# A change to a kernel

A Trainium2 kernel in Tile for eight cores. Each change is traced through the code before it is run; then its result is given, and at the end why.

## The inputs

From the reference program:

~~~python
kernel_name = 'mk_macaron_d1_jaxref_r8_08ded8'
~~~

The reference program's inputs, by name, type and shape, before any split over the cores:

~~~text
L0_attn_x: bfloat16 [8, 512, 256]
L0_attn_w_q: bfloat16 [256, 2048]
L0_attn_w_kv: bfloat16 [256, 1024]
L0_attn_w_dense: bfloat16 [2048, 256]
L0_ffn_sim_matrix: bfloat16 [256, 16]
L0_ffn_gates: bfloat16 [16]
L0_ffn_q_proj: bfloat16 [16, 256, 128]
L0_ffn_k_proj: bfloat16 [16, 256, 128]
L0_ffn_v_proj: bfloat16 [16, 256, 128]
L0_ffn_o_proj: bfloat16 [16, 128, 256]
~~~

## The kernel

This version passes the check below.

~~~python
from concourse import mybir, bass
from concourse.libnrt import PhysicalAddress, get_dma_mask_from_physical, logical_to_physical_core_id
F32 = mybir.dt.float32
BF = mybir.dt.bfloat16
FP16 = mybir.dt.float16
FR = mybir.dt.float32r
A = mybir.ActivationFunctionType
OP = mybir.AluOpType
AX = mybir.AxisListType
P = 128
T = 4
C = 256
E = 16
H = 128
S = 512
GROUPS = 4
HPG = 4
HEADS = 16
EPS = 1e-5
SCALE = 128.0 ** -0.5
NEG = -1.0e30
NX = 6
POOL_E = ((1, 2, 4, 6, 8, 10, 13, 15), (1, 3, 5, 7, 9, 12, 14), (1, 3, 5, 7, 10, 12), (1, 3, 5, 7, 10, 12))
LN2 = 0.6931471805599453
def input_shard_spec():
    return {"L0_attn_x": (("core_a", "core_b", "hbm"), None, None)}
def kernel(tc, ins, outs):
    nc = tc.nc
    x_in = ins["L0_attn_x"]
    out = outs[0]
    with tc.sbuf_pool(name="const", bufs=1) as cp, tc.sbuf_pool(name="work", bufs=1) as wp, tc.sbuf_pool(name="rot", bufs=2) as rp, tc.psum_pool(name="ps", bufs=1) as pp, tc.tile_pool(name="dr", bufs=1, space=bass.MemoryType.DRAM) as dp:
        TAGS = {"U": 2, "B": 2, "C": 2, "D": 2}
        def ps(shape=(P, 512), dt=F32, name="ps", tag="C"):
            return pp.tile(list(shape), dt, name=name, tag=tag, bufs=TAGS[tag])
        x0 = cp.tile([P, T, C], BF, name="x0")
        nc.sync.dma_start(out=x0[:], in_=x_in[0].rearrange("(t p) c -> p t c", p=P))
        sim = cp.tile([P, 2, E], BF, name="sim")
        nc.scalar.dma_start(out=sim[:], in_=ins["L0_ffn_sim_matrix"][:, :].rearrange("(p t) e -> p t e", t=2))
        gat = cp.tile([P, E], BF, name="gat")
        nc.scalar.dma_start(out=gat[:], in_=ins["L0_ffn_gates"][:].partition_broadcast(P))
        W = cp.tile([P, 3, E, 2, H], BF, name="W", tag="sh")
        for c4 in range(4):
            for j, n in enumerate("qkv"):
                src = ins[f"L0_ffn_{n}_proj"][c4 * 4:(c4 + 1) * 4].rearrange("e (p t) h -> p e t h", t=2)
                nc.sync.dma_start(out=W[:, j, c4 * 4:(c4 + 1) * 4], in_=src)
        O = cp.tile([P, E, C], BF, name="O")
        nc.sync.dma_start(out=O[:], in_=ins["L0_ffn_o_proj"][:, :, :].rearrange("e h c -> h e c"))
        Wq = cp.tile([P, 2, HEADS * H], BF, name="Wq")
        nc.sync.dma_start(out=Wq[:], in_=ins["L0_attn_w_q"][:, :].rearrange("(p t) e -> p t e", t=2))
        Wkv = cp.tile([P, 2, 2 * GROUPS * H], BF, name="Wkv")
        nc.sync.dma_start(out=Wkv[:], in_=ins["L0_attn_w_kv"][:, :].rearrange("(p t) e -> p t e", t=2))
        Wd = cp.tile([P, HEADS, C], BF, name="Wd")
        nc.sync.dma_start(out=Wd[:], in_=ins["L0_attn_w_dense"][:, :].rearrange("(h d) c -> d h c", d=P))
        nc.scalar.preload_act_table_set("natural_log_exp_and_others")
        idf = cp.tile([P, P], F32, name="idf")
        nc.gpsimd.memset(idf[:], 0.0)
        nc.gpsimd.affine_select(idf[:], idf[:], pattern=[[1, P]], compare_op=OP.not_equal, fill=1.0, base=0, channel_multiplier=-1)
        idb = cp.tile([P, P], BF, name="idb")
        nc.gpsimd.tensor_copy(idb[:], idf[:])
        idh = cp.tile([P, P], FP16, name="idh")
        nc.gpsimd.tensor_copy(idh[:], idf[:])
        maskn = cp.tile([P, P], BF, name="maskn")
        nc.gpsimd.memset(maskn[:], 0.0)
        nc.gpsimd.affine_select(maskn[:], maskn[:], pattern=[[-1, P]], compare_op=OP.is_ge, fill=NEG, base=0, channel_multiplier=1)
        ones = cp.tile([P, P], F32, name="ones")
        nc.gpsimd.memset(ones[:], 1.0)
        oneb = cp.tile([P, 1], BF, name="oneb")
        nc.gpsimd.memset(oneb[:], 1.0)
        b10 = cp.tile([P, 1], F32, name="b10")
        nc.gpsimd.memset(b10[:], 10.0 * LN2)
        epsb = cp.tile([P, 1], F32, name="epsb")
        nc.gpsimd.memset(epsb[:], EPS)
        sel = cp.tile([E, 6, P], FP16, name="sel")
        nc.gpsimd.memset(sel[:], 0.0)
        nc.gpsimd.affine_select(sel[:], sel[:], pattern=[[-1, 6], [0, P]], compare_op=OP.not_equal, fill=1.0, base=0, channel_multiplier=1)
        def bc_t(ap, n):
            return ap.unsqueeze(1).to_broadcast([P, n, E])
        def bc_e(ap, n):
            return ap.unsqueeze(2).to_broadcast([P, n, E])
        def ln_moments(src, nm, tiles):
            n = len(tiles)
            mv = wp.tile([P, n, 2], F32, name=f"mv_{nm}")
            for k, i in enumerate(tiles):
                st = rp.tile([P, 6], F32, name=f"st_{nm}", tag="bnst", bufs=4)
                nc.vector.bn_stats(st[:], src[:, i, :])
                nc.vector.bn_aggr(mv[:, k, :], st[:])
            return mv
        def ln_scales(mv, nm, n):
            vv = wp.tile([P, 2, n], F32, name=f"vv_{nm}")
            nc.vector.tensor_scalar(vv[:, 0, :], mv[:, :, 1], EPS, None, OP.add)
            rv = wp.tile([P, n], F32, name=f"rv_{nm}")
            nc.vector.reciprocal(rv[:], vv[:, 0, :])
            nc.vector.scalar_tensor_tensor(rv[:], mv[:, :, 1], float(C), rv[:], OP.mult, OP.mult)
            nc.vector.tensor_scalar(vv[:, 1, :], rv[:], 1e-24, float(2.0 ** 50), OP.max, OP.mult)
            ee = wp.tile([P, 2, n], F32, name=f"ee_{nm}")
            nc.scalar.activation(ee[:], vv[:], A.Ln)
            nc.scalar.activation(ee[:], ee[:], A.Exp, scale=-0.5)
            return ee
        def route_steps(raw, mv, ee, nm, first, n):
            r2 = wp.tile([P, n, E], F32, name=f"r2_{nm}")
            if first:
                for i in range(n):
                    nc.vector.scalar_tensor_tensor(r2[:, i, :], simst[:, 1, :], mv[:, i, 0:1], raw[:, i, :], OP.mult, OP.subtract)
                nc.vector.tensor_tensor(r2[:], r2[:], bc_t(isim[:], n), OP.mult)
            else:
                nc.vector.scalar_tensor_tensor(r2[:], raw, -1.0, bc_t(isim[:], n), OP.mult, OP.mult)
            if nm == "a0":
                finish_sig()
            f = wp.tile([P, n], F32, name=f"f_{nm}")
            if first:
                nc.vector.scalar_tensor_tensor(f[:], ee[:, 1, :], -float(2.0 ** 25), ee[:, 0, :], OP.mult, OP.mult)
            else:
                nc.vector.tensor_scalar(f[:], ee[:, 1, :], -float(2.0 ** 25), None, OP.mult)
            L = wp.tile([P, n, E], F32, name=f"L_{nm}")
            for i in range(n):
                nc.vector.scalar_tensor_tensor(L[:, i, :], r2[:, i, :], f[:, i:i + 1], sig[:], OP.mult, OP.subtract)
            top = wp.tile([P, n, 8], F32, name=f"top_{nm}")
            for i in range(n):
                nc.vector.max(top[:, i, :], L[:, i, :])
            mp = wp.tile([P, n], F32, name=f"mp_{nm}")
            nc.vector.tensor_scalar(mp[:], top[:, :, 0], 0.0, None, OP.max)
            G = wp.tile([P, n, E], F32, name=f"G_{nm}")
            nc.vector.scalar_tensor_tensor(G[:], L[:], 0.0, bc_e(mp[:], n), OP.max, OP.subtract)
            w = wp.tile([P, n, E], F32, name=f"w_{nm}")
            nc.scalar.activation(w[:], G[:], A.Exp)
            yield
            ina = wp.tile([P, n], F32, name=f"ina_{nm}")
            nc.vector.tensor_scalar(ina[:], top[:, :, 0], 0.0, None, OP.is_le)
            fb = wp.tile([P, n, E], F32, name=f"fb_{nm}")
            nc.vector.memset(top[:, :, 2:8], 3.0e38)
            for i in range(n):
                nc.vector.match_replace(fb[:, i, :], in_to_replace=top[:, i, :], in_values=L[:, i, :], imm_value=1.0e38)
            nc.vector.scalar_tensor_tensor(fb[:], fb[:], 1.0e38, bc_e(ina[:], n), OP.is_equal, OP.mult)
            nc.vector.scalar_tensor_tensor(w[:], L[:], 0.0, w[:], OP.is_gt, OP.mult)
            nc.vector.tensor_tensor(w[:], w[:], fb[:], OP.max)
            rs = wp.tile([P, n], F32, name=f"rs_{nm}")
            nc.vector.tensor_reduce(rs[:], w[:], axis=AX.X, op=OP.add)
            nc.vector.reciprocal(rs[:], rs[:])
            yield w, rs
        x0T = wp.tile([P, 2, S], BF, name="x0T")
        raw1 = [None, None]
        def x0_turn(p, tag):
            pt = ps((P, 2, 2, P), BF, name="x0T_ps", tag=tag)
            for u in range(2):
                for t in range(2):
                    nc.tensor.transpose(pt[:, t, u, :], x0[:, 2 * p + u, t::2], idb[:])
            return pt
        def x0_copy(p, pt):
            nc.scalar.copy(x0T[:, :, p * 256:(p + 1) * 256], pt[:].rearrange("p t u k -> p t (u k)"))
        def x0_raw(p, tag):
            raw1[p] = r = ps((P, 2, E), F32, name="raw1", tag=tag)
            for u in range(2):
                i = 2 * p + u
                for t in range(2):
                    nc.tensor.matmul(r[:, u, :], lhsT=x0T[:, t, i * P:(i + 1) * P], rhs=sim[:, t, :], start=(t == 0), stop=(t == 1))
        ET = mybir.EngineType
        ms = tc.manual_schedule(engines={ET.PE, ET.Activation, ET.DVE})
        ms.__enter__()
        simf = cp.tile([P, 2, 2, E], F32, name="simf")
        nc.vector.tensor_tensor(simf[:, :, 0, :], sim[:], sim[:], OP.mult)
        nc.vector.tensor_copy(simf[:, :, 1, :], sim[:])
        pt0 = x0_turn(0, "C")
        cs_ps = ps(name="cs_ps", tag="D")
        for t in range(2):
            nc.tensor.matmul(cs_ps[:, 0:2 * E], lhsT=ones[:], rhs=simf[:, t].rearrange("p a e -> p (a e)"), start=(t == 0), stop=(t == 1))
        x0_copy(0, pt0)
        x0_raw(0, "C")
        pt1 = x0_turn(1, "D")
        mv0 = ln_moments(x0, "a0", (0, 1))
        simst = cp.tile([P, 2, E], F32, name="simst")
        nc.vector.tensor_scalar(simst[:, 0, :], cs_ps[:, 0:E], 1e-24, None, OP.max)
        nc.vector.tensor_copy(simst[:, 1, :], cs_ps[:, E:2 * E])
        isim = cp.tile([P, E], F32, name="isim")
        nc.scalar.activation(isim[:], simst[:, 0, :], A.Ln, scale=float(2.0 ** 20))
        nc.scalar.activation(isim[:], isim[:], A.Exp, scale=-0.5, bias=b10[:])
        sig = cp.tile([P, E], F32, name="sig")
        def scales0():
            ee = ln_scales(mv0, "a0", 2)
            nc.vector.tensor_scalar(sig[:], gat[:], -1.0, 80.0, OP.mult, OP.min)
            nc.scalar.activation(sig[:], sig[:], A.Exp)
            nc.scalar.copy(x0T[:, :, 256:512], pt1[:].rearrange("p t u k -> p t (u k)"))
            return ee
        def finish_sig():
            nc.vector.tensor_scalar(sig[:], sig[:], 1.0, None, OP.add)
            nc.vector.reciprocal(sig[:], sig[:])
        st1 = [(mv0, scales0()), None]
        wr1 = wp.tile([P, T, E], F32, name="wr1")
        wm1 = wp.tile([P, T, E], F32, name="wm1")
        wn1 = wp.tile([P, T, E], F32, name="wn1")
        def route1(p):
            mv, ee = st1[p]
            steps = route_steps(raw1[p][:], mv, ee, f"a{p}", True, 2)
            next(steps)
            yield
            w1, rs = next(steps)
            sl = slice(2 * p, 2 * p + 2)
            for u in range(2):
                nc.vector.tensor_scalar(wr1[:, 2 * p + u], w1[:, u], rs[:, u:u + 1], ee[:, 0, u:u + 1], OP.mult, OP.mult)
            yield
            nc.vector.scalar_tensor_tensor(wm1[:, sl], wr1[:, sl], -1.0, bc_e(mv[:, :, 0], 2), OP.mult, OP.mult)
            nc.vector.tensor_tensor(wn1[:, sl], w1[:], bc_e(rs[:], 2), OP.mult)
        ra = route1(0)
        next(ra)
        next(ra)
        csw_ps = ps(name="csw_ps")
        def csw_in(e4):
            for e in range(4 * e4, 4 * e4 + 4):
                for j in range(3):
                    for t in range(2):
                        nc.tensor.matmul(csw_ps[:, j * E + e:j * E + e + 1], lhsT=W[:, j, e, t, :], rhs=oneb[:], start=(t == 0), stop=(t == 1))
        f1 = wp.tile([P, 3072], F32, name="f1")
        acc = f1[:, 0:1536].rearrange("p (t c) -> p t c", t=T)
        accP = f1[:, 1536:3072].rearrange("p (t c) -> p t c", t=T)
        pool_first = [True] * T
        def qkv_unit(i, e, first):
            pt = ps((P, 3, H), F32, name="P_ps", tag="UBD"[e % 3] if i < 2 else "UB"[e % 2])
            for t in range(2):
                nc.tensor.matmul(pt[:], lhsT=x0T[:, t, i * P:(i + 1) * P], rhs=W[:, :, e, t, :], start=(t == 0), stop=(t == 1))
            pf = pt[:].rearrange("p j h -> p (j h)")
            ws = wr1[:, i, e:e + 1]
            if e in POOL_E[i]:
                if pool_first[i]:
                    nc.scalar.activation(accP[:, i, :], pf, A.Copy, scale=ws)
                    pool_first[i] = False
                else:
                    tmp = rp.tile([P, 3 * H], F32, name="tmpP", tag="tmpP", bufs=4)
                    nc.scalar.activation(tmp[:], pf, A.Copy, scale=ws)
                    nc.gpsimd.tensor_tensor(accP[:, i, :], accP[:, i, :], tmp[:], OP.add)
            elif first:
                nc.scalar.activation(acc[:, i, :], pf, A.Copy, scale=ws)
            else:
                nc.vector.scalar_tensor_tensor(acc[:, i, :], pf, ws, acc[:, i, :], OP.mult, OP.add)
        qT1 = wp.tile([P, S], F32, name="qT1")
        kT1 = wp.tile([P, S], F32, name="kT1")
        def mean_corr(i):
            cp_ = ps((P, 3 * H), F32, name="corr_ps", tag="CD"[i] if i < 2 else "U")
            nc.tensor.matmul(cp_[:], lhsT=wmT[:, i * P:(i + 1) * P], rhs=cswT[:], start=True, stop=True)
            return cp_
        def mean_first(p):
            for i in (2 * p, 2 * p + 1):
                nc.scalar.copy(accP[:, i, :], mean_corr(i)[:])
                pool_first[i] = False
        def qkv_finish(i):
            nc.vector.tensor_tensor(acc[:, i, :], accP[:, i, :], acc[:, i, :], OP.add)
            if i < 2:
                nc.vector.tensor_tensor(acc[:, i, :], mean_corr(i)[:], acc[:, i, :], OP.add)
            tp = ps((P, 2, P), F32, name="qkT_ps", tag="CD"[i] if i < 2 else "U")
            for j in range(2):
                nc.tensor.transpose(tp[:, j, :], acc[:, i, j * H:(j + 1) * H], idf[:])
            nc.scalar.copy(qT1[:, i * P:(i + 1) * P], tp[:, 0, :])
            nc.scalar.copy(kT1[:, i * P:(i + 1) * P], tp[:, 1, :])
        def softmax_rows(sc, L, pdst, nm, norm=True):
            mx = rp.tile([P, 1], F32, name=f"smx_{nm}", tag="smx", bufs=8)
            nc.vector.tensor_reduce(mx[:], sc[:, 0:L], axis=AX.X, op=OP.max)
            nc.vector.tensor_scalar(mx[:], mx[:], -SCALE, None, OP.mult)
            sm = rp.tile([P, 1], F32, name=f"ssm_{nm}", tag="ssm", bufs=8)
            nc.scalar.activation(pdst, sc[:, 0:L], A.Exp, bias=mx[:], scale=SCALE, accum_out=sm[:])
            nc.vector.reciprocal(sm[:], sm[:])
            if norm:
                nc.vector.tensor_scalar(pdst, pdst, sm[:], None, OP.mult)
            return sm
        aoT1 = wp.tile([P, S], FP16, name="aoT1")
        V1 = wp.tile([P, T, H], FP16, name="V1")
        rs1 = wp.tile([P, T], F32, name="rs1")
        def ffn1_attn(i):
            L = (i + 1) * P
            tag = "CD"[i] if i < 2 else "U"
            nc.vector.tensor_copy(V1[:, i, :], acc[:, i, 2 * H:3 * H])
            sc = ps(name="sc1", tag=tag)
            if i:
                nc.tensor.matmul(sc[:, 0:i * P], lhsT=qT1[:, i * P:(i + 1) * P], rhs=kT1[:, 0:i * P], start=True, stop=True)
            nc.tensor.matmul(sc[:, i * P:L], lhsT=qT1[:, i * P:(i + 1) * P], rhs=kT1[:, i * P:L], start=True, stop=False)
            nc.tensor.matmul(sc[:, i * P:L], lhsT=idb[:], rhs=maskn[:], start=False, stop=True)
            pr = rp.tile([P, S], FP16, name="pr1", tag="pr1", bufs=2)
            rs = softmax_rows(sc, L, pr[:, 0:L], "f1", norm=False)
            nc.vector.tensor_scalar(rs1[:, i:i + 1], rs[:], 0.5, None, OP.mult)
            yield
            ptp = ps((P, T, P), FP16, name="PT1_ps", tag=tag)
            for j in range(i + 1):
                nc.tensor.transpose(ptp[:, j, :], pr[:, j * P:(j + 1) * P], idh[:])
            pts = rp.tile([P, T, P], FP16, name="PT1", tag="PT1", bufs=2)
            nc.scalar.copy(pts[:, 0:i + 1, :], ptp[:, 0:i + 1, :])
            yield
            ao = ps((P, P), F32, name="ao1", tag=tag)
            for j in range(i + 1):
                nc.tensor.matmul(ao[:], lhsT=V1[:, j, :], rhs=pts[:, j, :], start=(j == 0), stop=(j == i))
            nc.scalar.copy(aoT1[:, i * P:(i + 1) * P], ao[:])
        x1 = wp.tile([P, T, C], F32, name="x1")
        wT = wp.tile([E, 4, 256], FP16, name="wT")
        wdr = [dp.tile([E, 256], FP16, name=f"wdr{k}") for k in range(4)]
        def spread(k, wsrc, tag, e0, eng):
            if k not in spreads:
                spreads[k] = wp.tile([P, E, 256], FP16, name=f"wbc{k}", tag=f"wbc{k % 2}")
            bc = spreads[k]
            wT_ps = ps((E, 256), F32, name="wT_ps", tag=tag)
            for u in range(2):
                nc.tensor.transpose(wT_ps[:, u * P:(u + 1) * P], wsrc[:, u, :], idf[:])
            (nc.vector.tensor_copy if k >= 2 else nc.scalar.copy)(wT[:, k, :], wT_ps[:])
            eng.dma_start(out=wdr[k][e0:E], in_=wT[e0:E, k, :])
            for ea, eb in ((e0, 6), (6, E)):
                if ea < eb:
                    eng.dma_start(out=bc[:, ea:eb], in_=wdr[k][ea:eb].partition_broadcast(P))
            for e in range(0, e0, 2):
                bp = ps((P, 2, 256), F32, name="wbc_ps", tag=tag)
                for u in range(2):
                    nc.tensor.matmul(bp[:, u, :], lhsT=sel[:, e + u, :], rhs=wT[:, k, :], start=True, stop=True)
                nc.scalar.copy(bc[:, e:e + 2, :], bp[:])
            return bc
        spreads = {}
        wbc1 = [None, None]
        def ffn1_o(i):
            op_ = ps((P, C), F32, name="o1_ps", tag="C" if i < 2 else "U")
            for q4 in range(4):
                wa = rp.tile([P, 4, P], FP16, name="wa1", tag="wa3", bufs=4)
                nc.vector.tensor_tensor(wa[:], aoT1[:, i * P:(i + 1) * P].unsqueeze(1).to_broadcast([P, 4, P]), wbc1[i // 2][:, 4 * q4:4 * q4 + 4, i % 2 * P:(i % 2 + 1) * P], OP.mult)
                for k in range(4):
                    e = 4 * q4 + k
                    nc.tensor.matmul(op_[:], lhsT=wa[:, k, :], rhs=O[:, e, :], start=(e == 0), stop=(e == E - 1))
                if q4 < 3:
                    yield
            nc.vector.scalar_tensor_tensor(x1[:, i, :], op_[:], rs1[:, i:i + 1], x0[:, i, :], OP.mult, OP.add)
            yield
        def g_qkv(p):
            for e in range(E):
                for i in (2 * p, 2 * p + 1):
                    qkv_unit(i, e, e == 0)
                    yield
        def g_chain(p):
            for i in (2 * p, 2 * p + 1):
                qkv_finish(i)
                yield
            if p == 0:
                for i in range(2):
                    for _ in ffn1_attn(i):
                        pass
                    yield
                return
            pair = [ffn1_attn(i) for i in (2, 3)]
            for _ in range(3):
                for a in pair:
                    next(a, None)
                yield
        def g_o(p):
            for i in (2 * p, 2 * p + 1):
                yield from ffn1_o(i)
        def run(*gens, drain=True):
            lists = [(g, n) for g, n in gens]
            total = max(n for _, n in lists)
            done = [0] * len(lists)
            for k in range(total):
                for q, (g, n) in enumerate(lists):
                    while done[q] * total < (k + 1) * n:
                        done[q] += 1
                        next(g, None)
            for g, _ in lists if drain else ():
                for _ in g:
                    pass
        def seq(*gens):
            for g in gens:
                yield from g
        wmT = wp.tile([E, S], FR, name="wmT")
        def wm_in(p):
            wmT_ps = ps((E, 2, P), F32, name="wmT_ps")
            for u in range(2):
                nc.tensor.transpose(wmT_ps[:, u, :], wm1[:, 2 * p + u, :], idf[:])
            nc.scalar.copy(wmT[:, p * 256:(p + 1) * 256], wmT_ps[:].rearrange("p u k -> p (u k)"))
        q0 = g_qkv(0)
        def units(n):
            for _ in range(n):
                next(q0)
        units(6)
        csw_in(0)
        x0_raw(1, "C")
        ms.__exit__(None, None, None)
        tc.no_sync_barrier()
        with tc.manual_schedule(engines={ET.PE}):
            units(2)
            mv1 = ln_moments(x0, "a1", (2, 3))
            st1[1] = (mv1, ln_scales(mv1, "a1", 2))
            units(4)
            rb = route1(1)
            next(rb)
            csw_in(1)
            units(2)
            next(rb)
            units(6)
            for r in (ra, rb):
                next(r, None)
            csw_in(2)
            units(2)
            wm_in(0)
            units(10)
            csw_in(3)
        csw = wp.tile([P, 3 * E], F32, name="csw")
        nc.scalar.copy(csw[:], csw_ps[:, 0:3 * E])
        cswT_ps = ps((E, 3 * H), F32, name="cswT_ps")
        for j in range(3):
            nc.tensor.transpose(cswT_ps[:, j * H:(j + 1) * H], csw[:, j * E:(j + 1) * E], idf[:])
        cswT = wp.tile([E, 3 * H], FR, name="cswT")
        nc.scalar.copy(cswT[:], cswT_ps[:])
        for p in range(2):
            wbc1[p] = spread(p, wn1[:, 2 * p:2 * p + 2], "C", 0, nc.sync)
        c0 = g_chain(0)
        next(c0)
        next(c0)
        wm_in(1)
        mean_first(1)
        q1 = g_qkv(1)
        run((c0, 2), (q1, 6), drain=False)
        run((q1, 12), (g_o(0), 8), drain=False)
        run((q1, 4), drain=False)
        xnT = wp.tile([P, 2, S], FP16, name="xnT")
        kT = wp.tile([P, GROUPS, S], FP16, name="kT")
        V = wp.tile([P, T, GROUPS, H + 1], FP16, name="V")
        nc.gpsimd.memset(V[:, :, :, H:H + 1], 1.0)
        ctxT = wp.tile([P, 2, HEADS, 256], FP16, name="ctxT")
        x2 = wp.tile([P, T, C], F32, name="x2")
        rsall = wp.tile([P, T, HEADS], F32, name="rsall")
        def attn_in(p, tag):
            tl = (2 * p, 2 * p + 1)
            mv2 = wp.tile([P, 2, 2], F32, name=f"mv_b{p}")
            rstd = wp.tile([P, 2], F32, name=f"rstd_b{p}")
            for u, i in enumerate(tl):
                st = rp.tile([P, 6], F32, name=f"st_b{p}", tag="bnst", bufs=4)
                nc.vector.bn_stats(st[:], x1[:, i, :])
                nc.vector.bn_aggr(mv2[:, u, :], st[:])
            nc.scalar.activation(rstd[:], mv2[:, :, 1], A.Ln, bias=epsb[:])
            nc.scalar.activation(rstd[:], rstd[:], A.Exp, scale=-0.5)
            pt = ps((P, 2, 2, P), FP16, name="xnT_ps", tag=tag)
            for u, i in enumerate(tl):
                xn = rp.tile([P, C], FP16, name="xn2", tag="xn2", bufs=2)
                nc.vector.tensor_scalar(xn[:], x1[:, i, :], mv2[:, u, 0:1], rstd[:, u:u + 1], OP.subtract, OP.mult)
                for t in range(2):
                    nc.tensor.transpose(pt[:, t, u, :], xn[:, t::2], idh[:])
            sl = slice(p * 256, (p + 1) * 256)
            nc.scalar.copy(xnT[:, :, sl], pt[:].rearrange("p t u k -> p t (u k)"))
            for g2 in range(GROUPS // 2):
                pt = ps((P, 2, 256), F32, name="k_ps", tag=tag)
                for u in range(2):
                    g = 2 * g2 + u
                    for t in range(2):
                        nc.tensor.matmul(pt[:, u, :], lhsT=Wkv[:, t, g * H:(g + 1) * H], rhs=xnT[:, t, sl], start=(t == 0), stop=(t == 1))
                nc.scalar.copy(kT[:, 2 * g2:2 * g2 + 2, sl], pt[:])
                yield
            for i in tl:
                pt = ps((P, GROUPS, H), F32, name="v_ps", tag=tag)
                for t in range(2):
                    nc.tensor.matmul(pt[:], lhsT=xnT[:, t, i * P:(i + 1) * P], rhs=Wkv[:, t, GROUPS * H:2 * GROUPS * H], start=(t == 0), stop=(t == 1))
                nc.vector.tensor_copy(V[:, i, :, 0:H], pt[:])
        class Heads:
            def __init__(self, p, h0):
                self.p, self.h0, self.g = p, h0, h0 // HPG
                self.sl = slice(p * 256, (p + 1) * 256)
            def q(self):
                qp = ps((P, 2, 256), F32, name="q_ps", tag="D")
                for u in range(2):
                    h = self.h0 + u
                    for t in range(2):
                        nc.tensor.matmul(qp[:, u, :], lhsT=Wq[:, t, h * H:(h + 1) * H], rhs=xnT[:, t, self.sl], start=(t == 0), stop=(t == 1))
                self.qh = rp.tile([P, 2, 256], FP16, name="qh", tag="qh", bufs=3)
                (nc.vector.tensor_copy if self.p else nc.scalar.copy)(self.qh[:], qp[:])
            def scores(self):
                nj = 2 * self.p + 2
                self.PT = PT = rp.tile([P, 4, 2, 256], FP16, name="PT", tag="PT", bufs=3)
                for j in range(nj):
                    sc = ps((P, 2, 256), F32, name="sc", tag="BBDB"[j] if self.p else "B")
                    q0 = 0 if j < nj - 1 else P
                    for u in range(2):
                        nc.tensor.matmul(sc[:, u, q0:], lhsT=kT[:, self.g, j * P:(j + 1) * P], rhs=self.qh[:, u, q0:], start=True, stop=True)
                    nc.scalar.activation(PT[:, j, :, q0:], sc[:, :, q0:], A.Exp, scale=SCALE)
                    if j >= nj - 2:
                        nc.gpsimd.affine_select(PT[:, j, :, q0:q0 + P], PT[:, j, :, q0:q0 + P], pattern=[[0, 2], [1, P]], compare_op=OP.is_ge, fill=0.0, base=0, channel_multiplier=-1)
            def av(self):
                h0 = self.h0
                self.ctx = rp.tile([P, 2, 2, H], FP16, name="ctx", tag="ctx", bufs=4)
                for u2 in range(2):
                    i = 2 * self.p + u2
                    av = ps((P, 2, H + 1), F32, name="av_ps", tag="C")
                    for u in range(2):
                        for j in range(i + 1):
                            nc.tensor.matmul(av[:, u, :], lhsT=self.PT[:, j, u, u2 * P:(u2 + 1) * P], rhs=V[:, j, self.g, :], start=(j == 0), stop=(j == i))
                    rs = rsall[:, i, h0:h0 + 2]
                    nc.vector.reciprocal(rs, av[:, :, H])
                    nc.vector.tensor_tensor(self.ctx[:, :, u2, :], av[:, :, 0:H], rs.unsqueeze(2).to_broadcast([P, 2, H]), OP.mult)
            def out(self):
                if self.p == 0 or self.h0 < HEADS - 4:
                    nc.sync.dma_start_transpose(out=ctxT[:, self.p, self.h0:self.h0 + 2, :].rearrange("d u (a k) -> d (u a) k", a=2), in_=self.ctx[:].rearrange("k u a d -> k (u a d)"))
                    return
                tp = ps((P, 2, 2, P), FP16, name="ctxT_ps", tag="D")
                for u2 in range(2):
                    for u in range(2):
                        nc.tensor.transpose(tp[:, u, u2, :], self.ctx[:, u, u2, :], idh[:])
                dst = ctxT[:, self.p, self.h0:self.h0 + 2, :]
                src = tp[:].rearrange("p u a k -> p u (a k)")
                nc.vector.tensor_copy(dst, src)
        def g_heads(p):
            hs = [Heads(p, h0) for h0 in range(0, HEADS, 2)]
            n = len(hs)
            for k in range(n + 3):
                if k < n:
                    hs[k].q()
                if 0 <= k - 1 < n:
                    hs[k - 1].scores()
                if 0 <= k - 2 < n:
                    hs[k - 2].av()
                if 0 <= k - 3 < n:
                    hs[k - 3].out()
                yield
        def dense_mm(i, tag="U", heads=range(HEADS), pt=None):
            if pt is None:
                pt = ps((P, C), F32, name="d_ps", tag=tag)
            for h in heads:
                nc.tensor.matmul(pt[:], lhsT=ctxT[:, i // 2, h, i % 2 * P:(i % 2 + 1) * P], rhs=Wd[:, h, :], start=(h == 0), stop=(h == HEADS - 1))
            return pt
        def dense_add(i, pt):
            nc.vector.tensor_tensor(x2[:, i, :], pt[:], x1[:, i, :], OP.add)
        def dense(i):
            dense_add(i, dense_mm(i))
        xhT = wp.tile([P, 2, S], FP16, name="xhT")
        xlT = wp.tile([P, 2, S], FP16, name="xlT")
        wbc = [None, None]
        def ffn2_route(p):
            tl = (2 * p, 2 * p + 1)
            mv3 = ln_moments(x2, f"c{p}", tl)
            ee3 = ln_scales(mv3, f"c{p}", 2)
            raw3 = ps((P, 2, E), F32, name="raw3", tag="U")
            pts = [ps((P, 2, 2, P), FP16, name="xhT_ps", tag="U"), ps((P, 2, 2, P), FP16, name="xlT_ps", tag="U")]
            sl = slice(p * 256, (p + 1) * 256)
            for u, i in enumerate(tl):
                xf = rp.tile([P, C], F32, name="xf3", tag="xf3", bufs=2)
                nc.vector.tensor_scalar(xf[:], x2[:, i, :], mv3[:, u, 0:1], ee3[:, 0, u:u + 1], OP.subtract, OP.mult)
                xh = rp.tile([P, C], FP16, name="xh3", tag="xh3", bufs=2)
                nc.scalar.copy(xh[:], xf[:])
                xl = rp.tile([P, C], FP16, name="xl3", tag="xl3", bufs=2)
                nc.vector.tensor_tensor(xl[:], xf[:], xh[:], OP.subtract)
                for t in range(2):
                    nc.tensor.transpose(pts[0][:, t, u, :], xh[:, t::2], idh[:])
                    nc.tensor.transpose(pts[1][:, t, u, :], xl[:, t::2], idh[:])
            nc.scalar.copy(xhT[:, :, sl], pts[0][:].rearrange("p t u k -> p t (u k)"))
            nc.vector.tensor_copy(xlT[:, :, sl], pts[1][:].rearrange("p t u k -> p t (u k)"))
            for u, i in enumerate(tl):
                n = 0
                for src in (xhT, xlT):
                    for t in range(2):
                        nc.tensor.matmul(raw3[:, u, :], lhsT=src[:, t, i * P:(i + 1) * P], rhs=sim[:, t, :], start=(n == 0), stop=(n == 3))
                        n += 1
            w3, rs3 = list(route_steps(raw3[:], mv3, ee3, f"c{p}", False, 2))[-1]
            nc.vector.tensor_tensor(w3[:], w3[:], bc_e(rs3[:], 2), OP.mult)
            wbc[p] = spread(2 + p, w3, "U", 6 if p else 0, nc.scalar)
        qT3 = wp.tile([P, S], FR, name="qT3")
        kT3 = wp.tile([P, S], FR, name="kT3")
        V3 = wp.tile([P, T, H], FP16, name="V3")
        def x_tile(p, e):
            X = rp.tile([P, 2, 256], FP16, name="X3", tag="X3", bufs=NX)
            x_fill(X, p, e)
            return X
        def x_fill(X, p, e):
            nc.vector.tensor_tensor(X[:], xhT[:, :, p * 256:(p + 1) * 256], wbc[p][:, e, :].unsqueeze(1).to_broadcast([P, 2, 256]), OP.mult)
        def ffn2_qkv(p, pre=(), late=0):
            rest = []
            def v_mm(e, X):
                for t in range(2):
                    for u in range(2):
                        nc.tensor.matmul(vp[:, u, :], lhsT=X[:, t, u * P:(u + 1) * P], rhs=W[:, 2, e, t, :], start=e == 0 and t == 0 and u == 0, stop=e == E - 1 and t == 1, skip_group_check=True)
            sl = slice(p * 256, (p + 1) * 256)
            qk = ps((P, 2, 256), F32, name="qk3_ps", tag="D" if p == 0 else "B")
            vp = ps((P, 2, H), F32, name="v3_ps", tag="D" if p == 0 else "B")
            for e in range(E):
                X = pre[e] if e < len(pre) else x_tile(p, e)
                for t in range(2):
                    st, sp = (e == 0 and t == 0), (e == E - 1 and t == 1)
                    for j in range(2):
                        nc.tensor.matmul(qk[:, j, :], lhsT=W[:, j, e, t, :], rhs=X[:, t, :], start=st and j == 0, stop=sp, skip_group_check=True)
                if e < E - late:
                    v_mm(e, X)
                else:
                    rest.append((e, X))
                yield
            nc.scalar.copy(qT3[:, sl], qk[:, 0, :])
            nc.vector.tensor_copy(kT3[:, sl], qk[:, 1, :])
            if late:
                yield
            for e, X in rest:
                v_mm(e, X)
            nc.scalar.copy(V3[:, 2 * p:2 * p + 2, :], vp[:])
            yield
        xo = wp.tile([P, T, C], BF, name="xo")
        def ffn2_out(i):
            p, u = i // 2, i % 2
            L = (i + 1) * P
            sc = ps(name="sc3")
            if i:
                nc.tensor.matmul(sc[:, 0:i * P], lhsT=qT3[:, i * P:(i + 1) * P], rhs=kT3[:, 0:i * P], start=True, stop=True)
            nc.tensor.matmul(sc[:, i * P:L], lhsT=qT3[:, i * P:(i + 1) * P], rhs=kT3[:, i * P:L], start=True, stop=False)
            nc.tensor.matmul(sc[:, i * P:L], lhsT=idb[:], rhs=maskn[:], start=False, stop=True)
            pr = rp.tile([P, S], FP16, name="pr3", tag="pr3", bufs=2)
            rs = softmax_rows(sc, L, pr[:, 0:L], "f3", norm=False)
            nc.vector.tensor_scalar(rs[:], rs[:], 0.5, None, OP.mult)
            yield
            ptp = ps((P, T, P), FP16, name="PT3_ps")
            for j in range(i + 1):
                nc.tensor.transpose(ptp[:, j, :], pr[:, j * P:(j + 1) * P], idh[:])
            pts = rp.tile([P, T, P], FP16, name="PT3", tag="PT3", bufs=2)
            nc.scalar.copy(pts[:, 0:i + 1, :], ptp[:, 0:i + 1, :])
            yield
            ao = ps((P, P), F32, name="ao3")
            for j in range(i + 1):
                nc.tensor.matmul(ao[:], lhsT=V3[:, j, :], rhs=pts[:, j, :], start=(j == 0), stop=(j == i))
            aoT = rp.tile([P, P], FP16, name="aoT3", tag="aoT3", bufs=2)
            nc.scalar.copy(aoT[:], ao[:])
            yield
            op_ = ps((P, C), F32, name="o3_ps", tag="U")
            for q4 in range(4):
                wa = rp.tile([P, 4, P], FP16, name="wa3", tag="wa3", bufs=4)
                nc.vector.tensor_tensor(wa[:], aoT[:].unsqueeze(1).to_broadcast([P, 4, P]), wbc[p][:, 4 * q4:4 * q4 + 4, u * P:(u + 1) * P], OP.mult)
                for k in range(4):
                    e = 4 * q4 + k
                    nc.tensor.matmul(op_[:], lhsT=wa[:, k, :], rhs=O[:, e, :], start=(e == 0), stop=(e == E - 1))
                if q4 == 1:
                    yield
            nc.vector.scalar_tensor_tensor(xo[:, i, :], op_[:], rs[:], x2[:, i, :], OP.mult, OP.add)
        def exact_attention():
            def head(g, hh):
                pt = ps(name="qx_ps")
                for t in range(2):
                    nc.tensor.matmul(pt[:], lhsT=Wq[:, t, bass.ds(g * (HPG * H) + hh * H, H)], rhs=xnT[:, t, :], start=(t == 0), stop=(t == 1))
                qh = rp.tile([P, 2, 256], FP16, name="qhx", tag="qh", bufs=3)
                qv = qh[:].rearrange("p a b -> p (a b)")
                nc.scalar.copy(qv, pt[:])
                for i in range(T):
                    L = (i + 1) * P
                    sc = ps(name="scx")
                    if i:
                        nc.tensor.matmul(sc[:, 0:i * P], lhsT=qv[:, i * P:(i + 1) * P], rhs=kT[:, bass.ds(g, 1), 0:i * P], start=True, stop=True)
                    nc.tensor.matmul(sc[:, i * P:L], lhsT=qv[:, i * P:(i + 1) * P], rhs=kT[:, bass.ds(g, 1), i * P:L], start=True, stop=False)
                    nc.tensor.matmul(sc[:, i * P:L], lhsT=idb[:], rhs=maskn[:], start=False, stop=True)
                    pr = rp.tile([P, S], FP16, name="prx", tag="pr3", bufs=2)
                    softmax_rows(sc, L, pr[:, 0:L], "x")
                    tp = ps((P, T, P), FP16, name="PTx_ps")
                    for j in range(i + 1):
                        nc.tensor.transpose(tp[:, j, :], pr[:, j * P:(j + 1) * P], idh[:])
                    pts = rp.tile([P, T, P], FP16, name="PTx", tag="PT3", bufs=2)
                    nc.scalar.copy(pts[:, 0:i + 1, :], tp[:, 0:i + 1, :])
                    ct = ps((P, P), F32, name="ctx_psx")
                    for j in range(i + 1):
                        nc.tensor.matmul(ct[:], lhsT=V[:, j, bass.ds(g, 1), 0:H], rhs=pts[:, j, :], start=(j == 0), stop=(j == i))
                    nc.vector.tensor_copy(ctxT[:, i // 2, bass.ds(g * HPG + hh, 1), i % 2 * P:(i % 2 + 1) * P], ct[:].unsqueeze(1))
            with tc.For_i(0, GROUPS) as g:
                with tc.For_i(0, HPG) as hh:
                    head(g, hh)
            with tc.For_i(0, 2) as p:
                with tc.For_i(0, 2) as u:
                    pt = ps((P, C), F32, name="dx_ps")
                    for h in range(HEADS):
                        nc.tensor.matmul(pt[:], lhsT=ctxT[:, bass.ds(p, 1), h, bass.ds(u * P, P)], rhs=Wd[:, h, :], start=(h == 0), stop=(h == HEADS - 1))
                    nc.vector.tensor_tensor(x2[:, bass.ds(2 * p + u, 1), :], pt[:].unsqueeze(1), x1[:, bass.ds(2 * p + u, 1), :], OP.add)
            ffn2_route(0)
            for e, X in enumerate(pre):
                x_fill(X, 0, e)
        a1 = wp.tile([P, T * HEADS], F32, name="rng1")
        a2 = wp.tile([P, 1], F32, name="rng2")
        fi = wp.tile([1, 1], mybir.dt.int32, name="rng")
        def range_rows():
            rv = rsall[:].rearrange("p t h -> p (t h)")
            nc.vector.tensor_scalar(a1[:], rv, 0.0, None, OP.is_gt)
            nc.vector.scalar_tensor_tensor(a1[:], rv, 256.0, a1[:], OP.is_le, OP.mult)
            nc.vector.tensor_reduce(a2[:], a1[:], axis=AX.X, op=OP.min)
        def range_count():
            fp = ps((1, 1), F32, name="rng_ps")
            nc.tensor.matmul(fp[:], lhsT=a2[:], rhs=ones[:, 0:1], start=True, stop=True)
            nc.vector.tensor_copy(fi[:], fp[:])
        def range_load():
            return nc.values_load(fi[0:1, 0:1], min_val=0, max_val=P)
        a0 = attn_in(0, "C")
        next(a0)
        run((q1, 10))
        c1 = g_chain(1)
        next(c1)
        next(c1)
        next(c1)
        next(c1)
        run((a0, 2))
        next(c1)
        g0 = g_heads(0)
        next(g0)
        run((g_o(1), 8), (g0, 3), drain=False)
        run((attn_in(1, "U"), 1))
        run((g0, 6))
        g1 = g_heads(1)
        next(g1)
        next(g1)
        dense(0)
        dense(1)
        ffn2_route(0)
        for _ in range(8):
            next(g1)
        with tc.block(), tc.manual_schedule(engines={ET.PE, ET.DVE}):
            early = range(HEADS - 2)
            d2 = dense_mm(2, "B", early)
            d3 = dense_mm(3, "B", early)
            range_rows()
            pre = [x_tile(0, e) for e in range(NX)]
            run((g1, 1))
            range_count()
            late = range(HEADS - 2, HEADS)
            dense_mm(2, "B", late, d2)
            dense_mm(3, "B", late, d3)
            good = range_load()
        with tc.If(good < P, preferred_fallthrough_block=True):
            exact_attention()
        dense_add(2, d2)
        dense_add(3, d3)
        q3 = ffn2_qkv(0, pre)
        for _ in range(NX):
            next(q3)
        ffn2_route(1)
        run((q3, 16 - NX))
        outs_ = [ffn2_out(i) for i in range(T)]
        def step(*tiles):
            for i in tiles:
                next(outs_[i], None)
                yield
        q3 = ffn2_qkv(1, late=4)
        first = step(0, 1, 0, 1, 0, 1)
        for k in range(E):
            next(q3)
            if k in (1, 3, 6, 8, 11, 13):
                next(first)
        next(q3)
        run((step(2, 3), 2))
        next(q3)
        run((step(0, 0, 2, 1, 3, 2, 1, 3, 2, 2, 3, 3), 12))
        every = cp.tile([P, T, 7, C], BF, name="every", tag="sh")
        with tc.collective(replica_groups=[list(range(8))], shared_outs=[every[:]], sems=T) as cc:
            recv = cc.sems
            for arm in tc.SwitchCoreId([ET.Pool, ET.SP], n=128):
                r = arm.logical % 8
                root = arm.logical - r
                if r == 0:
                    cc.wait_entry_barrier(synchronizes=[every[:]])
                    masks = [get_dma_mask_from_physical(logical_to_physical_core_id(root + k), logical_to_physical_core_id(root)) for k in range(1, 8)]
                    total = sum(bin(m).count("1") for m in masks)
                    for i in range(T):
                        nc.sync.dma_start(out=out[0, i * P:(i + 1) * P, :], in_=xo[:, i, :])
                        cc.wait_inc(recv[i], total, acquire=[every[:, i]])
                        nc.sync.dma_start(out=out[1:8, i * P:(i + 1) * P, :].rearrange("b p c -> p b c"), in_=every[:, i])
                else:
                    src = logical_to_physical_core_id(arm.logical)
                    dst = logical_to_physical_core_id(root)
                    pa = PhysicalAddress.from_phys(dst, node_id=arm.node_id_4)
                    for i in range(T):
                        cc.remote_dma(every[:, i, r - 1, :], xo[:, i, :], remote_sem=recv[i], pid=pa.pnc, routing_id=pa.rid, dma_engine_mask=get_dma_mask_from_physical(src, dst))
~~~

## The check

Each version is built for the chip and then run in the instruction-level simulator with its race detector on. The run must end, and the outputs must be finite and agree with the reference within bounds. A version can fail by a data race, a semaphore race, a deadlock, NaN or inf, wrong values, a read of memory that it has not written, or a refusal by the build. The simulator fills memory that was never written with NaN and refuses most reads of bytes that still belong to an earlier tile. Tile gives a tile its slot at its first write; tiles of one tag take their slots in the order in which the code first writes them, while other ready work may be reordered; a deadlock over slots is found when the kernel is built.

## Change 1, to the kernel above

~~~diff
--- before.py
+++ after.py
@@ -519,12 +519,12 @@
         xhT = wp.tile([P, 2, S], FP16, name="xhT")
         xlT = wp.tile([P, 2, S], FP16, name="xlT")
         wbc = [None, None]
-        def ffn2_route(p):
+        def ffn2_route(p, tag="U"):
             tl = (2 * p, 2 * p + 1)
             mv3 = ln_moments(x2, f"c{p}", tl)
             ee3 = ln_scales(mv3, f"c{p}", 2)
-            raw3 = ps((P, 2, E), F32, name="raw3", tag="U")
-            pts = [ps((P, 2, 2, P), FP16, name="xhT_ps", tag="U"), ps((P, 2, 2, P), FP16, name="xlT_ps", tag="U")]
+            raw3 = ps((P, 2, E), F32, name="raw3", tag=tag)
+            pts = [ps((P, 2, 2, P), FP16, name="xhT_ps", tag=tag), ps((P, 2, 2, P), FP16, name="xlT_ps", tag=tag)]
             sl = slice(p * 256, (p + 1) * 256)
             for u, i in enumerate(tl):
                 xf = rp.tile([P, C], F32, name="xf3", tag="xf3", bufs=2)
@@ -546,7 +546,7 @@
                         n += 1
             w3, rs3 = list(route_steps(raw3[:], mv3, ee3, f"c{p}", False, 2))[-1]
             nc.vector.tensor_tensor(w3[:], w3[:], bc_e(rs3[:], 2), OP.mult)
-            wbc[p] = spread(2 + p, w3, "U", 6 if p else 0, nc.scalar)
+            wbc[p] = spread(2 + p, w3, tag, 6 if p else 0, nc.scalar)
         qT3 = wp.tile([P, S], FR, name="qT3")
         kT3 = wp.tile([P, S], FR, name="kT3")
         V3 = wp.tile([P, T, H], FP16, name="V3")
@@ -654,7 +654,7 @@
                     for h in range(HEADS):
                         nc.tensor.matmul(pt[:], lhsT=ctxT[:, bass.ds(p, 1), h, bass.ds(u * P, P)], rhs=Wd[:, h, :], start=(h == 0), stop=(h == HEADS - 1))
                     nc.vector.tensor_tensor(x2[:, bass.ds(2 * p + u, 1), :], pt[:].unsqueeze(1), x1[:, bass.ds(2 * p + u, 1), :], OP.add)
-            ffn2_route(0)
+            ffn2_route(0, "D")
             for e, X in enumerate(pre):
                 x_fill(X, 0, e)
         a1 = wp.tile([P, T * HEADS], F32, name="rng1")
@@ -692,19 +692,25 @@
         dense(0)
         dense(1)
         ffn2_route(0)
-        for _ in range(8):
+        for _ in range(5):
             next(g1)
+        d2 = dense_mm(2, "U", range(4))
+        next(g1)
+        d3 = dense_mm(3, "U", range(4))
+        next(g1)
+        dense_mm(2, "U", range(4, 8), d2)
+        next(g1)
+        dense_mm(3, "U", range(4, 8), d3)
         with tc.block(), tc.manual_schedule(engines={ET.PE, ET.DVE}):
-            early = range(HEADS - 2)
-            d2 = dense_mm(2, "B", early)
-            d3 = dense_mm(3, "B", early)
+            dense_mm(2, "U", range(8, HEADS - 2), d2)
             range_rows()
-            pre = [x_tile(0, e) for e in range(NX)]
             run((g1, 1))
             range_count()
+            dense_mm(3, "U", range(8, HEADS - 2), d3)
+            pre = [x_tile(0, e) for e in range(NX)]
             late = range(HEADS - 2, HEADS)
-            dense_mm(2, "B", late, d2)
-            dense_mm(3, "B", late, d3)
+            dense_mm(2, "U", late, d2)
+            dense_mm(3, "U", late, d3)
             good = range_load()
         with tc.If(good < P, preferred_fallthrough_block=True):
             exact_attention()
~~~

### Trace

1. The hunks in order.
 - `ffn2_route(p, tag="U")`: the PSUM tag of `raw3`, the two `pts` tiles and `spread`'s `wT_ps` becomes a parameter.
 - `exact_attention`: calls `ffn2_route(0, "D")` in place of tag U.
 - Main line: eight `next(g1)` become 5+1+1+1, with `dense_mm` calls for heads 0–3 and 4–7 of tiles 2 and 3 placed between and after them, on tag U instead of B.
 - Block: `dense_mm(2, ..., range(8, 14), d2)` now precedes `range_rows()`. The d3 part and `pre` move behind `range_count()`, and the last two heads stay at the end. The name `early` is removed.

2. Parameter. `ffn2_route` has no other local called `tag`, and `route_steps` takes none. The calls `ffn2_route(0)` and `ffn2_route(1)` keep "U". `early` has no remaining use. `late` in the block and the `late` parameter of `ffn2_qkv` are separate names. `pre` is still bound before `exact_attention()` runs. Nothing is unbound.

3. Does each early `dense_mm` read heads already written? `g_heads(1)` has n = 8 and steps k = 0..10. At step k, `hs[k - 3].out()` writes heads 2(k-3) and 2(k-3)+1. The two `next(g1)` before `dense(0)` run k = 0 and 1.
 - Five more run k = 2..6, so `out` has covered hs[0]..hs[3], heads 0–7. `dense_mm(2, "U", range(4))` reads 0–3.
 - k = 7 completes heads 8 and 9; d3 reads 0–3.
 - k = 8 completes heads 10 and 11; d2 reads 4–7.
 - k = 9 completes heads 12 and 13; d3 reads 4–7.
 - In the block, range 8..13 is covered by k ≤ 9.
 - `run((g1, 1))` runs k = 10, which is only `hs[7].out()`, heads 14 and 15; the `late` calls come after it.
 Every read follows its writer in code order. The heads below 12 arrive by `dma_start_transpose`, whose completion is a tracked dependency like any other write of `ctxT`.

4. Are the accumulations complete? d2 takes heads 0–3, 4–7, 8–13, 14–15; d3 takes the same four ranges. Each head appears once. `start=(h == 0)` fires in the first piece only and `stop=(h == HEADS - 1)` in the last. The pieces write the same tile, so they remain in sequence on TensorE.

5. Can another `start` clear the bits of an open group? The Trainium skill's page on PSUM says that a first matmul clears `has_written` over the whole 2 KiB bank in the quadrants it writes. A d tile is `(P, C)` F32, 1 KiB, padded to a bank of its own, so d2 and d3 hold the two U banks. Other groups issued meanwhile are `q_ps` (D), `sc` (B and D), `av_ps` (C), `ctxT_ps` (D) and `rng_ps` (C). None lies in a U bank, so neither partial sum loses its bits, although the groups now begin outside `tc.block()`. Opening earlier changes only how long the banks are held.

6. Slots of U before d2. The code writes first `d_ps` for tiles 0 and 1, then in `ffn2_route(0)` `xhT_ps`, `xlT_ps`, `raw3`, `wT_ps`. For p = 0, `e0 = 0`, so `range(0, e0, 2)` makes no `bp`. After these come d2 and d3. d2 waits for a slot freed when `raw3` has been read, and d3 for one freed when `wT_ps` has been copied by `nc.vector.tensor_copy`. Could that chain need something behind d2? It needs `x2` of tiles 0 and 1 and vector, scalar and PE work of the route, none of which depends on d2 or on later heads. `attn_in(1, "U")` was drained, and `g_o(1)` received its eight steps, including both reads of `o1_ps`. No cycle on U here.

7. U while d2 and d3 are held, up to `dense_add(2, d2)` and `dense_add(3, d3)` after the If. Steps of g1 use B, C and D. `range_count` uses the default C. Inside the If, `head` and the dense loop take C. `ffn2_route(0)` on U would have needed a slot that only code after the If frees; the diff sends it to D.

8. Is D free there? `run((g1, 1))` drains g1, and its last D tile, `ctxT_ps`, is read by `nc.vector.tensor_copy(dst, src)` in the block. The order in D is `xhT_ps`, `xlT_ps` (two slots), then `raw3` after the copies to `xhT` and `xlT`, then `wT_ps` after `r2` has read `raw3`. The `ps()` calls name `raw3` first, but its slot is given at its first write, which follows both copies, so two slots suffice. `qk3_ps` and `v3_ps` come after the If, when these are released. The second use of `wbc2` goes through `spreads`, so no new tile is taken.

9. Manual order in the block. PE: d2 heads 8–13, four transposes of hs[7], the `rng_ps` matmul, d3 heads 8–13, then the late heads. DVE: three range operations, the `ctxT` copy, the copy to `fi`, then six `x_tile` multiplies. The PE transposes need `hs[7].ctx`, made at k = 9 before the block. The DVE copy needs those transposes. The `rng_ps` matmul needs `a2`, which is ahead of the copy in the DVE order. `fi` needs that matmul. The late heads need the DVE copy, which precedes the X tiles. All edges run forward, so the question of a PE/DVE cycle closes.

10. Does `range_rows()` read a complete `rsall`? `av` writes `rs = rsall[:, i, h0:h0 + 2]`; hs[7].av runs at k = 9, and pair 0 finished earlier. Yes. `good = range_load()` follows `range_count()` and its copy to `fi`.

11. X tiles. Six `pre` tiles fill the six X3 slots, the first uses of that tag. They read `xhT` and `wbc[0]`, both written by `ffn2_route(0)` ahead of the block. The later tiles in `ffn2_qkv(0, pre)` wait for the matmuls of tile 0 and onward. Moving `pre` behind the range work changes only timing.

12. After the If: `dense_add` reads d2 and d3 from PSUM on VectorE, one PSUM input and one SBUF input each. That respects the limit of one PSUM tensor input in the Trainium skill's PSUM page. Then `ffn2_route(1)` takes U after both adds, which it needs anyway through `x2`; `bp` for e = 0, 2, 4 rotates in two slots. B is free for `ffn2_qkv(1)`. As to values in the fallback, `dense_add` writes over its tiles 2 and 3, but d2 and d3 hold the same heads as before the change, and whether the branch is taken does not depend on the diff.

13. Weighing. No SBUF is added, and the PSUM tags keep eight banks. The riskiest new access is the long hold of both U banks across the If, where a third U tile would stop the build. It is closed by `ffn2_route(0, "D")` and by the absence of U in `g_heads(1)`. The second risk is a head read too early, closed by the count in step 3. The forecast is a pass.

Verdict before the run: it passes the check (chance of passing: 91 in 100).

### Result

The version passed the check.

## Why change 1 passed

A near version deadlocked:

~~~text
concourse.bass_interp.DeadlockException: Deadlock detected!
Tile every_2792 (needed by I-2794, InstRemoteDMABroadcastHostgenTriggerAnt from kernel.py::740) is waiting for a slot of tag 'sh' of pool 'const' (bufs=1); all of that tag's slots are held by W_114.
Tile xhT_ps_2106 (needed by I-1930, BassTileConditionalBlock from kernel.py::715) is waiting for a slot of tag 'U' of pool 'ps' (bufs=2); all of that tag's slots are held by d_ps_1738, d_ps_1791.
If the tiles on a line above must be live at the same time, raise bufs= for their tag or give some of them another tag.
[cut]
~~~

From that version to this one:

~~~diff
--- before.py
+++ after.py
@@ -520,10 +520,10 @@
         xlT = wp.tile([P, 2, S], FP16, name="xlT")
         wbc = [None, None]
-        def ffn2_route(p):
+        def ffn2_route(p, tag="U"):
             tl = (2 * p, 2 * p + 1)
             mv3 = ln_moments(x2, f"c{p}", tl)
             ee3 = ln_scales(mv3, f"c{p}", 2)
-            raw3 = ps((P, 2, E), F32, name="raw3", tag="U")
-            pts = [ps((P, 2, 2, P), FP16, name="xhT_ps", tag="U"), ps((P, 2, 2, P), FP16, name="xlT_ps", tag="U")]
+            raw3 = ps((P, 2, E), F32, name="raw3", tag=tag)
+            pts = [ps((P, 2, 2, P), FP16, name="xhT_ps", tag=tag), ps((P, 2, 2, P), FP16, name="xlT_ps", tag=tag)]
             sl = slice(p * 256, (p + 1) * 256)
             for u, i in enumerate(tl):
@@ -547,5 +547,5 @@
             w3, rs3 = list(route_steps(raw3[:], mv3, ee3, f"c{p}", False, 2))[-1]
             nc.vector.tensor_tensor(w3[:], w3[:], bc_e(rs3[:], 2), OP.mult)
-            wbc[p] = spread(2 + p, w3, "U", 6 if p else 0, nc.scalar)
+            wbc[p] = spread(2 + p, w3, tag, 6 if p else 0, nc.scalar)
         qT3 = wp.tile([P, S], FR, name="qT3")
         kT3 = wp.tile([P, S], FR, name="kT3")
@@ -655,5 +655,5 @@
                         nc.tensor.matmul(pt[:], lhsT=ctxT[:, bass.ds(p, 1), h, bass.ds(u * P, P)], rhs=Wd[:, h, :], start=(h == 0), stop=(h == HEADS - 1))
                     nc.vector.tensor_tensor(x2[:, bass.ds(2 * p + u, 1), :], pt[:].unsqueeze(1), x1[:, bass.ds(2 * p + u, 1), :], OP.add)
-            ffn2_route(0)
+            ffn2_route(0, "D")
             for e, X in enumerate(pre):
                 x_fill(X, 0, e)
~~~

The change parks both U slots on `d2` and `d3` from before the block until `dense_add(2, d2)` and `dense_add(3, d3)`, which stand after the If. The place most likely to break is the fallback inside that If: `exact_attention` calls `ffn2_route` near its end, and with the default tag its `xhT_ps` would be a third U tile. `TAGS` gives U two slots, and the only reads that would release them come after the conditional block, so the block would wait for code behind itself.

The near version did exactly that. Its message has `xhT_ps_2106`, needed by a `BassTileConditionalBlock`, waiting for tag U while `d_ps_1738` and `d_ps_1791` hold it. The `every` line in the same message is likely only a consequence: it waits for `W`, which code after the If still reads.

The deciding lines are `ffn2_route(0, "D")` and the `tag` parameter that reaches `raw3`, `pts` and `spread`. D is free there: `ctxT_ps` is copied out in the block, and `qk3_ps` and `v3_ps` come later. Before this change, `d2` and `d3` sat on B, so the fallback's use of U was harmless.

The rule, that a tile waits until a slot of its tag is released, comes from the message and the code.

The trace in hindsight. The forecast was right. Steps 7 and 8 decided it: both U banks are held across the If, and the fallback's route is moved to D, whose slots are free by then.

Step 11 stands: "the first uses of that tag" is right for X3, and the later tiles do wait for the matmuls of tile 0 and onward. Step 13: "a third U tile would stop the build" is what the near run shows. Step 6 lists the route's writes as "`xhT_ps`, `xlT_ps`, `raw3`, `wT_ps`", which matches the code's order of first writes.

Recounted: heads 0–7 after the five further steps (k = 2 to 6), 11 steps in all, four pieces per tile. 

The pass settles the slot doubts of steps 6 to 9 for the build; chip behaviour was not run.

To carry over. When an accumulating PSUM tile is moved to another tag and held across a conditional block, count every tile of that tag first written inside the branch, including those made by helper functions, against the slots left.
